# A change to a kernel

A Trainium2 kernel in raw Bass. Each change is traced through the code before it is run; then its result is given, and at the end why.

## The inputs

From the reference program:

~~~python
kernel_name = 'mk_gps_d2_gnn_r16_e8e491'
~~~

The reference program's inputs, by name, type and shape:

~~~text
x: float32 [625, 512]
src: int32 [10000]
dst: int32 [10000]
edge_type_2: int32 [10000]
L0_gnn_basis1: float32 [30, 512, 512]
L0_gnn_att1: float32 [2, 30]
L0_gnn_gate_w1: float32 [2, 512, 1]
L0_gnn_root1: float32 [512, 512]
L0_gnn_bias1: float32 [512]
L0_gnn_basis2: float32 [30, 512, 512]
L0_gnn_att2: float32 [2, 30]
L0_gnn_gate_w2: float32 [2, 512, 1]
L0_gnn_root2: float32 [512, 512]
L0_gnn_bias2: float32 [512]
L0_mix_kqv_w: float32 [512, 1536]
L0_mix_kqv_b: float32 [1536]
L0_mix_proj_w: float32 [512, 512]
L0_mix_proj_b: float32 [512]
L0_mix_n1_g: float32 [512]
L0_mix_n1_b: float32 [512]
L0_mix_n2_g: float32 [512]
L0_mix_n2_b: float32 [512]
L0_mix_mlp_w1: float32 [512, 512]
L0_mix_mlp_b1: float32 [512]
L0_mix_mlp_w2: float32 [512, 512]
L0_mix_mlp_b2: float32 [512]
L0_mix_w: float32 [256, 512]
L0_ffn_router_w: float32 [64, 512]
L0_ffn_w1: float32 [128, 512]
L0_ffn_b1: float32 [128]
L0_ffn_w2: float32 [512, 128]
L0_ffn_b2: float32 [512]
L1_gnn_norm1_g: float32 [512]
L1_gnn_norm1_b: float32 [512]
L1_gnn_norm2_g: float32 [512]
L1_gnn_norm2_b: float32 [512]
L1_gnn_W_conv: float32 [512, 512]
L1_gnn_b_conv: float32 [512]
L1_gnn_Wq: float32 [512, 512]
L1_gnn_Wk: float32 [512, 512]
L1_gnn_Wv: float32 [512, 512]
L1_gnn_Wo: float32 [512, 512]
L1_gnn_proj: float32 [256, 64]
L1_mix_w_qkv: float32 [1536, 512]
L1_mix_w_proj: float32 [512, 512]
L1_mix_b_proj: float32 [512]
L1_ffn_Wg: float32 [512, 8]
L1_ffn_bg: float32 [8]
L1_ffn_W1: float32 [8, 512, 2048]
L1_ffn_b1: float32 [8, 2048]
L1_ffn_W2: float32 [8, 2048, 512]
L1_ffn_b2: float32 [8, 512]
~~~

## The kernel

This version passes the check below. Parts that the changes do not touch are left out, as marked.

~~~python
import concourse.bass as bass
from concourse import mybir
from contextlib import ExitStack
N = 625
H = 512
NE = 10000
P = 125
TT = N // P
KT = H // 128
ET = NE // P
EP = ET // 2
NB = 30
M = 256
E0 = 64
CAP = 512
F0 = 128
E1, F1 = 8, 2048
HEADS, DH = 8, 64
NA = 128
HALF = ((0, 312), (312, 313))
ROW = TT * H
COLW = 626
SLOT = 2624
COLS = [("n1_g", 4), ("n1_b", 4), ("kq_b", 8), ("n2_g", 4), ("n2_b", 4), ("mlp_b1", 4), ("bias1", 4),
# ... lines 25 to 29 left out
NCOLS = _at
ROWS = {"v_b": 0, "proj_b": 1, "mlp_b2": 2, "bias2": 3, "ffn_b2": 4}
PSUM_ORDER = [("xnT", 5), ("hT", 5), ("rng", 1), ("A", 20),
              ("kq", 16), ("v", 5), ("wk", 3), ("xdk", 1), ("wq", 3), ("xdq", 1),
              ("qpT", 5), ("kptv", 2), ("ks", 1), ("D", 1), ("yT", 8), ("proj", 5), ("h2T", 5), ("m1", 8), ("m2", 5),
              ("gate1", 1), ("Z1", 16), ("h1T", 8), ("gate2", 1), ("h1r", 5), ("Z2", 16), ("o2", 5),
              ("xfT", 5), ("rt", 1), ("hf", 2), ("pos", 1), ("fy", 5),
              ("AnT", 7), ("xn2T", 5), ("xbr", 5), ("agg", 8), ("conv", 8),
              ("aq", 1), ("ak", 1), ("av", 1), ("ad", 1), ("uk", 4), ("uq", 4), ("kv", 3), ("qfT", 4),
              ("at", 2), ("atT", 1), ("ha", 1),
              ("xq", 8), ("xk", 5), ("xv", 5), ("xkv", 1), ("xo", 8), ("xp", 8), ("x3r", 5),
              ("xeT", 5), ("el", 1), ("en", 1), ("combT", 2), ("eb2", 5)]
TILE0, _at = {}, 0
for _n, _c in PSUM_ORDER:
    TILE0[_n] = _at
    _at += _c
ACT_READS = [("xnT", 5), ("hT", 5), ("A", 20), ("kq", 16), ("v", 5), ("xdk", 1), ("wk", 5), ("xdq", 1), ("wq", 5),
             ("qpT", 5), ("kptv", 2), ("ks", 1), ("yT", 8), ("proj", 5), ("h2T", 5), ("m1", 8), ("m2", 5),
             ("gate1", 1), ("Z1", 16), ("h1T", 8), ("gate2", 1), ("h1r", 5), ("Z2", 16), ("xfT", 5), ("hf", 2),
             ("AnT", 7), ("xn2T", 5), ("xbr", 5), ("agg", 8), ("conv", 8), ("aq", 1), ("ak", 1), ("av", 1), ("ad", 1),
             ("uk", 8), ("uq", 8), ("kv", 3), ("qfT", 4), ("atT", 1), ("ha", 1), ("xv", 5), ("xo", 8), ("xeT", 5),
             ("combT", 2)]
READ0, _at = {}, 0
for _n, _c in ACT_READS:
    READ0[_n] = _at
    _at += _c
def gps_two_layers(nc, I, out):
    f32, f16, i32 = mybir.dt.float32, mybir.dt.float16, mybir.dt.int32
    ALU, ACT, AX = mybir.AluOpType, mybir.ActivationFunctionType, mybir.AxisListType
    ctx = ExitStack()
    with ctx:
        def sb(name, shape, dt=f32):
            return ctx.enter_context(nc.sbuf_tensor(name, shape, dt))
        sems = {}
        def S(name):
            if name not in sems:
                sems[name] = ctx.enter_context(nc.semaphore(name))
            return sems[name]
        slot = [sb(f"slot{i}", [128, SLOT]) for i in range(8)]
        weights = sb("weights", [128, 20736])
        AT = sb("AT", [P, 2, TT, N])
        bank = [ctx.enter_context(nc.psum_tensor(f"bank{i}", [128, 512], f32)) for i in range(8)]
        ident = sb("ident", [128, 128])
        ones = sb("ones", [128, 128])
        tri = sb("tri", [P, P])
        tmp = sb("tmp", [128, 2, 512])
        zero = sb("zero", [1, 320], f16)
        cols = sb("cols", [128, NCOLS])
        att = sb("att", [128, 2, 2, NB])
        gate_w = sb("gate_w", [128, 2, KT, 2])
        eps = sb("eps", [128, 3])
        st = sb("st", [128, TT, 6])
        mv = sb("mv", [128, TT, 2])
        sd = sb("sd", [128, TT])
        rs = sb("rs", [128, TT])
        gates = sb("gates", [P, 2, TT, 2])
        edges = sb("edges", [P, 3, ET], i32)
        small = sb("small", [128, 1024])
        rng_i = sb("rng_i", [1, 16], i32)
        el_i = sb("el_i", [1, 16], i32)
        def row(s):
            return slot[s][0:P, 0:ROW].rearrange("p (j n) -> p j n", j=TT)
        def col(s):
            return slot[s][:, 0:KT * COLW].rearrange("p (k t) -> p k t", k=KT)
        def wmat(at, k=KT, n=H):
            return weights[:, at:at + k * n].rearrange("p (k n) -> p k n", k=k)
        def rowvec(name):
            return slot[7][0:P, ROWS[name] * H:(ROWS[name] + 1) * H]
        def colvec(name, k):
            return cols[:, COL_AT[name] + k:COL_AT[name] + k + 1]
        x, xn, xnT = row(0), row(1), col(2)
        basis = [wmat(2048 * u) for u in range(2)]
        wrel = [[wmat(4096 + 2048 * (2 * l + r)) for r in range(2)] for l in range(2)]
        kqv_w = wmat(12288, KT, 3 * H)
        proj_w, mlp_w1, mlp_w2 = wmat(12288), wmat(14336), wmat(16384)
        root = [wmat(12288), wmat(14336)]
        prm_w = wmat(18432, KT, M)
        ffn_rt, ffn_w1, ffn_w2 = wmat(19456, KT, E0), wmat(19712, KT, F0), weights[:, 20224:20736]
        Wq, Wk, Wv, Wo = wmat(0), wmat(2048), wmat(4096), wmat(6144)
        W_conv, w_proj2, w_qkv = wmat(8192), wmat(10240), wmat(12288, KT, 3 * H)
        projT = weights[:, 18432:18432 + M]
        Wg = wmat(18688, KT, E1)
        oh = weights[0:P, 8192:8192 + 1600].bitcast(f16)
        oh_src = [oh[:, 626 * u:626 * u + N] for u in range(2)]
        oh_dst = [oh[:, 1252 + 250 * u:1252 + 250 * u + 250] for u in range(2)]
        iota_src = oh[:, 1752:1752 + N]
        iota_dst = oh[:, 2378:2378 + 250]
        srcf = small[0:P, 0:ET]
        keyf = small[0:P, ET:ET * (1 + TT)].rearrange("p (j t) -> p j t", j=TT)
        dstf, relf = small[0:P, 480:560], small[0:P, 560:640]
        pres = tmp[0:P, 0, 0:TT * ET].rearrange("p (j t) -> p j t", j=TT)
        gez = tmp[0:P, 1, 0:TT * ET].rearrange("p (j t) -> p j t", j=TT)
        rg = small[0:1, 640:960]
        AT0 = AT[:, 0, :, :].rearrange("p j s -> p (j s)")
        AT1 = AT[:, 1, :, :].rearrange("p j s -> p (j s)")
        An = AT[:, 1, :, :]
        ew1 = [wmat(4096 * c) for c in range(4)]
        ew2 = [wmat(4096 * c + 2048) for c in range(4)]
        eb1 = sb("eb1", [128, E1 * F1 // 128])
        eb1_now = sb("eb1_now", [128, F1 // 128])
        eb2 = slot[7][0:E1, 512:1024]
        combT = slot[7][0:E1, 1024:1024 + N]
        aqT = slot[1][:, 0:512].rearrange("p (k t) -> p k t", k=KT)
        akT = slot[1][:, 512:1024].rearrange("p (k t) -> p k t", k=KT)
        sq_aq = slot[1][:, 1024:1536].rearrange("p (k t) -> p k t", k=KT)
        sq_ak = slot[1][:, 1536:2048].rearrange("p (k t) -> p k t", k=KT)
        haT = slot[1][:, 2048:2560].rearrange("p (k t) -> p k t", k=KT)
        qe = slot[3][:, 0:HEADS * M].rearrange("p (h m) -> p h m", h=HEADS)
        ke = slot[4][:, 0:HEADS * M].rearrange("p (h m) -> p h m", h=HEADS)
        qfT = slot[5][:, 0:HEADS * M].rearrange("p (h c t) -> p h c t", h=HEADS, c=2)
        v_aug = slot[7][:, 0:HEADS * (DH + 1)].rearrange("p (h d) -> p h d", h=HEADS)
        attn = slot[7][:, 520:1032]
        attnT = slot[7][:, 1032:1544].rearrange("p (k t) -> p k t", k=KT)
        kv_sb = slot[7][:, 1544:1544 + 1040].rearrange("p (g d) -> p g d", g=16)
        halfsum = sb("halfsum", [128, 2])
        kvb = slot[7][:, 0:512].rearrange("p (k e) -> p k e", k=KT)
        adiag = small[:, 16:32]
        amax_k, amax_kr, amax_q, abias_k, abias_q = (small[:, 32 + 8 * i:40 + 8 * i] for i in range(5))
        aden = small[:, 72:80]
        hb = col(3)
        comb = small[0:P, 128:128 + TT * E1].rearrange("p (j e) -> p j e", j=TT)
        kp = slot[4][0:P, 0:TT * M].rearrange("p (j m) -> p j m", j=TT)
        qp = slot[4][0:P, TT * M:2 * TT * M].rearrange("p (j m) -> p j m", j=TT)
        qpT = slot[6][:, 0:2 * COLW].rearrange("p (c t) -> p c t", c=2)
        kptvT = slot[6][:, 1252:1252 + 1024].rearrange("p (c n) -> p c n", c=2)
        xdk, xdq, ksum, rD = small[0:P, 960:965], small[0:P, 965:970], small[:, 970:972], small[0:P, 972:977]
        hfT = slot[3][:, 0:N]
        HEAD_ORDER = [0, 2, 1, 3, 4, 6, 5, 7]
        def ub(stage, h):
            at = HEAD_ORDER.index(h)
            return B(stage, at // 2)[:, M * (at % 2):M * (at % 2) + M]
        def table(s, i, e):
            return slot[s][0:P, TT * e * i:TT * e * (i + 1)].rearrange("p (j e) -> p j e", j=TT)
        rtp, eexp = table(6, 1, E0), small[0:P, 40:45]
        iota_e = sb("iota_e", [128, E0])
        def B(stage, n=0):
            return bank[(TILE0[stage] + n) % 8]
        freed = {}
        for name, count in PSUM_ORDER:
# ... lines 169 to 176 left out
        def filled(stage, count):
            return TILE0[stage] + count
        def claim(pe, stage, n=0):
            g = TILE0[stage] + n
            if g >= 8:
                name, value = freed[g - 8]
                if name in READ0:
                    pe.wait_ge(S("act_read"), READ0[name] + value)
                else:
                    pe.wait_ge(S(name + "_out"), value)
            return B(stage, n)
        block = ctx.enter_context(nc.Block())
        @block.sync
        def _(sp):
            def load(dst, src, name):
                sp.dma_start(dst, src).then_inc(S(name), 16)
            load(x, I["x"].rearrange("(j p) n -> p j n", p=P), "x_in")
            load(edges[:, :, :], I["edges"], "edges_in")
            load(att[:, :, :, :], I["att"].partition_broadcast(128), "att_in")
            for l in range(2):
                b = I[f"L0_gnn_basis{l + 1}"].rearrange("b (k p) n -> b p k n", p=128)
                done = S(f"w{l}_sum")
                for u in range(2):
                    if l == 1:
                        sp.wait_ge(S("w0_sum"), 4 * 14 + 2 * u + 2)
                    load(basis[u], b[u], f"basis_in{u}")
                with sp.Fori(1, NB // 2) as p:
                    for u in range(2):
                        sp.wait_ge(done, 4 * p + (2 * u - 2))
                        sp.dma_start(basis[u], b[bass.ds(2 * p + u, 1)].rearrange("o p k n -> (o p) k n")).then_inc(S(f"basis_in{u}"), 16)
            sp.wait_ge(S("w1_sum"), 4 * 15)
            load(Wq, I["L1_gnn_Wq"].rearrange("(k p) n -> p k n", p=128), "Wqkvo_in")
            load(Wk, I["L1_gnn_Wk"].rearrange("(k p) n -> p k n", p=128), "Wqkvo_in")
            sp.wait_ge(S("psum_full"), filled("h1T", 8))
            load(Wv, I["L1_gnn_Wv"].rearrange("(k p) n -> p k n", p=128), "Wqkvo_in")
            load(Wo, I["L1_gnn_Wo"].rearrange("(k p) n -> p k n", p=128), "Wqkvo_in")
            sp.wait_ge(S("psum_full"), filled("o2", 5))
            load(W_conv, I["L1_gnn_W_conv"].rearrange("(k p) n -> p k n", p=128), "Wconv_in")
            load(projT[0:64, :], I["projT"], "projT_in")
            load(projT[64:128, :], I["projT"], "projT_in")
            load(w_qkv, I["w_qkvT"].rearrange("(k p) n -> p k n", p=128), "wqkv_in")
            load(w_proj2, I["w_projT"].rearrange("(k p) n -> p k n", p=128), "wproj_in")
            load(Wg, I["L1_ffn_Wg"].rearrange("(k p) n -> p k n", p=128), "Wg_in")
            load(small[0:P, 0:E1], I["L1_ffn_bg"].partition_broadcast(P), "Wg_in")
            load(eb1[:, :], I["eb1"], "eb_in")
            sp.wait_ge(S("psum_full"), filled("ha", 1))
            load(eb2, I["L1_ffn_b2"], "eb_in")
            sp.wait_ge(S("elist"), 1)
            sp.wait_ge(S("psum_full"), filled("xp", 8))
            n_act = sp.value_load(el_i[0:1, 8:9], min_val=2, max_val=E1)
            w1v = I["L1_ffn_W1"].rearrange("e (k p) f -> e p k f", p=128)
            w2v = I["L1_ffn_W2"].rearrange("e (f p) n -> e p f n", p=128)
            def load_chunk(e, c):
                sp.dma_start(ew1[c], w1v[bass.ds(e, 1), :, :, 512 * c:512 * c + 512].rearrange("o p k f -> (o p) k f")).then_inc(S(f"ew_in{c}"), 16)
                sp.dma_start(ew2[c], w2v[bass.ds(e, 1), :, 4 * c:4 * c + 4, :].rearrange("o p f n -> (o p) f n")).then_inc(S(f"ew_in{c}"), 16)
            e = sp.value_load(el_i[0:1, 0:1], min_val=0, max_val=E1 - 1)
            for c in range(4):
                load_chunk(e, c)
            with sp.Fori(0, n_act - 1) as it:
                e = sp.value_load(el_i[0:1, bass.ds(it + 1, 1)], min_val=0, max_val=E1 - 1)
                for c in range(4):
                    sp.wait_ge(S("y_mm"), 16 * it + 4 * c + 5)
                    load_chunk(e, c)
            sp.wait_ge(S("result"), 1)
            sp.dma_start(out.rearrange("(j p) n -> p j n", p=P), x).then_inc(S("stored"), 16)
            sp.wait_ge(S("stored"), 16)
        @block.gpsimd
        def _(pool):
            step = [0]
            def link(ins):
                step[0] += 1
                ins.then_inc(S("pool_step"), 1)
                pool.wait_ge(S("pool_step"), step[0])
            link(pool.memset(ident[:, :], 0.0))
            link(pool.memset(ones[:, :], 1.0))
            link(pool.memset(zero[:, :], 0.0))
            link(pool.memset(halfsum[:, :], 0.5))
            link(pool.memset(eps[:, 0:1], 1e-5))
            link(pool.memset(eps[:, 1:2], 1e-3))
            link(pool.memset(eps[:, 2:3], -0.5))
            link(pool.affine_select(out=ident[:, :], in_=ident[:, :], compare_op=ALU.not_equal, fill=1.0,
                                    base=0, pattern=[[-1, 128]], channel_multiplier=1))
            link(pool.affine_select(out=tri[:, :], in_=ones[0:P, 0:P], compare_op=ALU.is_gt, fill=0.0,
                                    base=0, pattern=[[1, P]], channel_multiplier=-1))
            link(pool.affine_select(out=halfsum[:, 0:1], in_=halfsum[:, 0:1], compare_op=ALU.is_ge, fill=0.0,
                                    base=63, pattern=[[0, 1]], channel_multiplier=-1))
            link(pool.affine_select(out=halfsum[:, 1:2], in_=halfsum[:, 1:2], compare_op=ALU.is_ge, fill=0.0,
                                    base=-64, pattern=[[0, 1]], channel_multiplier=1))
            link(pool.iota(iota_src, pattern=[[1, N]], base=0, channel_multiplier=0, allow_small_or_imprecise_dtypes=True))
            link(pool.iota(iota_e[:, :], pattern=[[1, E0]], base=0, channel_multiplier=0, allow_small_or_imprecise_dtypes=True))
            pool.iota(iota_dst, pattern=[[1024, 2], [1, P]], base=0, channel_multiplier=0,
                      allow_small_or_imprecise_dtypes=True).then_inc(S("consts"), 1)
            pool.wait_ge(S("rows_in"), 16 * len(ROWS))
            for j in range(TT):
                pool.wait_ge(S("act_read"), READ0["v"] + j + 1)
                pool.tensor_tensor(row(3)[:, j, :], row(3)[:, j, :], rowvec("v_b"), ALU.add).then_inc(S("vrow"), 1)
            pool.wait_ge(S("vrow"), 5)
            pool.wait_ge(S("psum_full"), filled("kptv", 2))
            for j in range(TT):
                pool.tensor_tensor(row(3)[:, j, :], row(3)[:, j, :], rowvec("proj_b"), ALU.add).then_inc(S("vb"), 1)
            for j in range(TT):
                pool.wait_ge(S("act_read"), READ0["proj"] + j + 1)
                pool.wait_ge(S("vb"), j + 1)
                pool.tensor_tensor(row(4)[:, j, :], row(4)[:, j, :], row(3)[:, j, :], ALU.add).then_inc(S("y_row"), 1)
            link(pool.tensor_tensor(rowvec("mlp_b2"), rowvec("mlp_b2"), rowvec("bias2"), ALU.add))
            pool.wait_ge(S("xn_row"), 5)
            for j in range(TT):
                link(pool.tensor_tensor(x[:, j, :], x[:, j, :], rowvec("mlp_b2"), ALU.add))
            pool.wait_ge(S("y_row"), 5)
            for j in range(TT):
                pool.tensor_tensor(x[:, j, :], x[:, j, :], row(4)[:, j, :], ALU.add).then_inc(S("x_y"), 1)
            for j in range(TT):
                pool.wait_ge(S("act_read"), READ0["m2"] + j + 1)
                pool.wait_ge(S("x_y"), j + 1)
                pool.tensor_tensor(x[:, j, :], x[:, j, :], row(5)[:, j, :], ALU.add).then_inc(S("x_mix"), 1)
            pool.wait_ge(S("psum_full"), filled("Z2", 16))
            pool.tensor_tensor(AT0, AT0, AT1, ALU.add).then_inc(S("A_sum"), 1)
            pool.wait_ge(S("act_read"), READ0["ak"] + 1)
            pool.tensor_tensor(sq_ak, akT, akT, ALU.mult).then_inc(S("a_sq"), 1)
            pool.wait_ge(S("act_read"), READ0["aq"] + 1)
            pool.tensor_tensor(sq_aq, aqT, aqT, ALU.mult).then_inc(S("a_sq"), 1)
            pool.wait_ge(S("kmax"), 1)
            pool.partition_all_reduce(amax_kr, amax_k, 128, bass.bass_isa.ReduceOp.max).then_inc(S("kmax_all"), 1)
        @block.scalar
        def _(act):
            def load(dst, src, name):
                act.dma_start(dst, src).then_inc(S(name), 16)
            step = [0]
            def link(ins):
                step[0] += 1
                ins.then_inc(S("act_step"), 1)
                act.wait_ge(S("act_step"), step[0])
            def sqrt_for(n, e):
                act.wait_ge(S("ln_var"), n + 1)
                act.activation(sd[:, :] if e == 2 else sd[0:P, :], mv[0:P, :, 1:2].rearrange("p j o -> p (j o)"), ACT.Sqrt,
                               bias=eps[0:P, e:e + 1]).then_inc(S("ln_std"), 1)
            def copy_out(stage, n, dst, src, func=ACT.Copy, **kw):
                act.wait_ge(S("psum_full"), filled(stage, n + 1))
                act.activation(dst, src, func, **kw).then_inc(S("act_read"), 1)
            def transposed(stage, dst):
                for j in range(TT):
                    copy_out(stage, j, dst[:, :, P * j:P * j + P], B(stage, j)[:, 0:KT * P].rearrange("p (k t) -> p k t", k=KT))
# ... lines 319 to 352 left out
            def exps(w, xd, dst, xdv):
                copy_out(xd, 0, xdv, B(xd)[0:P, 0:TT])
                act.wait_ge(S("act_read"), READ0[xd] + 1)
                for j in range(TT):
                    act.wait_ge(S("psum_full"), filled(w, j // 2 + 1))
                    act.activation(dst[:, j, :], B(w, j // 2)[0:P, M * (j % 2):M * (j % 2) + M], ACT.Exp,
                                   bias=xdv[:, j:j + 1]).then_inc(S("act_read"), 1)
# ... lines 360 to 394 left out
            for j in range(TT):
                for r in range(2):
                    act.activation(row(3 + r)[:, j, :], xn[:, j, :], ACT.Copy, scale=gates[:, 0, j, r:r + 1]).then_inc(S("xg1"), 1)
            act.wait_ge(S("x_mix"), 5)
            for l, (Z, last) in enumerate((("Z1", "h1T"), ("Z2", "o2"))):
# ... lines 400 to 438 left out
            SC = float(DH) ** -0.25
# ... lines 440 to 456 left out
            for n in range(8 + TT):
                act.wait_ge(S("xmin"), n + 1)
                w = HALF[n % 2][1] if n < 8 else H
                t = tmp[:, n % 2, 0:w] if n < 8 else tmp[0:P, n % 2, 0:w]
                act.activation(t, t, ACT.Exp).then_inc(S("xexp"), 1)
            for j in range(TT):
                copy_out("xv", j, row(5)[:, j, :], B("xv", j)[0:P, :])
            for n in range(8):
                m, (a, w) = n // 2, HALF[n % 2]
                copy_out("xo", n, col(1)[:, m, a:a + w], B("xo", n)[:, 0:w])
            act.wait_ge(S("bn_var"), 2)
            act.activation(sd[:, 0:KT], mv[:, 0:KT, 1:2].rearrange("p j o -> p (j o)"), ACT.Sqrt, bias=eps[:, 0:1]).then_inc(S("bn_std"), 1)
            sqrt_for(5, 0)
            transposed("xeT", col(2))
            act.wait_ge(S("el_sub"), 1)
            act.activation(eexp, eexp, ACT.Exp).then_inc(S("el_exp"), 1)
            act.wait_ge(S("elist"), 1)
            act.wait_ge(S("eb_in"), 32)
            for n in range(2):
                w = (500, 125)[n]
                copy_out("combT", n, combT[:, 500 * n:500 * n + w], B("combT", n)[0:E1, 0:w])
            n_act = act.value_load(el_i[0:1, 8:9], min_val=2, max_val=E1)
            with act.Fori(0, n_act) as it:
                e = act.value_load(el_i[0:1, bass.ds(it, 1)], min_val=0, max_val=E1 - 1)
                act.wait_ge(S("eh_out"), 32 * it + 1)
                act.wait_ge(S("eb_in"), 32)
                act.activation(eb1_now[:, :], eb1[:, bass.ds(16 * e, 16)], ACT.Copy).then_inc(S("eb1_now"), 1)
                act.wait_ge(S("eb1_now"), it + 1)
                for f in range(16):
                    if f < 4:
                        act.wait_ge(S("y_mm"), 16 * it + 1)
                    else:
                        act.wait_ge(S("y_mm"), 16 * it + f - 2)
                    for hf in range(2):
                        a, w = HALF[hf]
                        n = 2 * f + hf
                        act.wait_ge(S("eh_mm"), 32 * it + n + 1)
                        act.activation(hb[:, f % 4, a:a + w], bank[5 + n % 3][:, 0:w], ACT.Silu,
                                       bias=eb1_now[:, f:f + 1]).then_inc(S("eh_out"), 1)
        @block.vector
        def _(dve):
            step = [0]
            def link(ins):
                step[0] += 1
                ins.then_inc(S("dve_step"), 1)
                dve.wait_ge(S("dve_step"), step[0])
            norms = [0]
            def layernorm(src, dst, name, wait=None):
                for j in range(TT):
                    if wait:
# ... lines 507 to 515 left out
                for j in range(TT):
                    dve.tensor_scalar(dst[:, j, :], src[:, j, :], mv[0:P, j, 0:1], rs[0:P, j:j + 1],
                                      ALU.subtract, ALU.mult).then_inc(S(name), 1)
            bns = [0]
            def batchnorm(src, dst, gain, name):
# ... lines 521 to 531 left out
                for k in range(KT):
                    dve.tensor_scalar(dst[:, k, 0:N], src[:, k, 0:N], mv[:, k, 0:1], rs[:, k:k + 1],
                                      ALU.subtract, ALU.mult).then_inc(S(name), 1)
            def bc(v, e):
                return v.unsqueeze(2).to_broadcast([P, TT, e])
            def iota_bc(e):
                return iota_e[0:P, 0:e].unsqueeze(1).to_broadcast([P, TT, e])
            def top_two(val, e, tables, best, low):
                eq, hot = tables[0], tables[1:3]
                idx = small[0:P, 20:25]
                for i in range(2):
                    link(dve.tensor_reduce(best[i], val, AX.X, ALU.max))
                    link(dve.tensor_tensor(eq, val, bc(best[i], e), ALU.is_equal))
                    link(dve.scalar_tensor_tensor(eq, eq, -float(e), iota_bc(e), ALU.mult, ALU.add))
                    link(dve.tensor_reduce(idx, eq, AX.X, ALU.min))
                    link(dve.tensor_tensor(hot[i], eq, bc(idx, e), ALU.is_equal))
                    if i == 0:
                        link(dve.scalar_tensor_tensor(tables[3], hot[0], -low, val, ALU.mult, ALU.add))
                        val = tables[3]
# ... lines 551 to 598 left out
            def sum_bases(l, p0, p1):
                done = S(f"w{l}_sum")
                if p0 == 0:
                    if l == 0:
                        dve.wait_ge(S("att_in"), 16)
                    for u in range(2):
                        dve.wait_ge(S(f"basis_in{u}"), 16 * (15 * l + 1))
                        for r in range(2):
                            if u == 0:
                                dve.tensor_scalar(wrel[l][r], basis[u], att[:, l, r, 0:1], None, ALU.mult).then_inc(done, 1)
                            else:
                                dve.wait_ge(done, r + 1)
# ... lines 611 to 622 left out
            dve.wait_ge(S("psum_full"), filled("D", 1))
            dve.tensor_scalar(rD, B("D")[0:P, 0:TT], 256e-8, None, ALU.add).then_inc(S("D_out"), 1)
            dve.wait_ge(S("D_out"), 1)
            dve.reciprocal(rD, rD).then_inc(S("rD"), 1)
# ... lines 627 to 636 left out
            T = [table(6, i, E0) for i in range(8)]
# ... lines 638 to 641 left out
            link(dve.tensor_reduce(b1, T[0], AX.X, ALU.max))
            dve.tensor_tensor(T[1], T[0], bc(b1, E0), ALU.subtract).then_inc(S("rt_sub"), 1)
            dve.wait_ge(S("rt_exp"), 1)
            link(dve.tensor_reduce(s1, T[1], AX.X, ALU.add))
# ... lines 646 to 652 left out
            pos = B("pos")[0:P, 0:TT * E0].rearrange("p (j e) -> p j e", j=TT)
            dve.tensor_scalar(T[2], pos, float(CAP) - 0.5, None, ALU.is_lt).then_inc(S("pos_out"), 1)
            dve.wait_ge(S("pos_out"), 1)
            link(dve.tensor_tensor(T[2], T[2], T[1], ALU.mult))
# ... lines 657 to 669 left out
            for j in range(TT):
                dve.tensor_scalar(AT[:, 0, j, :], AT[:, 0, j, :], deg[:, j:j + 1], None, ALU.mult).then_inc(S("A_mean"), 1)
            layernorm(x, row(1), "xn2_row", wait="x2")
            dve.memset(v_aug[:, :, DH:DH + 1], 1.0).then_inc(S("v_ones"), 1)
# ... lines 674 to 681 left out
            dve.wait_ge(S("act_read"), READ0["ad"] + 1)
            dve.scalar_tensor_tensor(abias_k, adiag[:, 8:16], -1.0, amax_kr, ALU.mult, ALU.subtract).then_inc(S("kbias"), 1)
            for n in range(4):
                dve.wait_ge(S("psum_full"), filled("uq", n + 1))
                h = HEAD_ORDER[2 * n]
                ins = dve.tensor_reduce(amax_q[:, h:h + 3:2], B("uq", n)[:, :].rearrange("p (h m) -> p h m", h=2), AX.X, ALU.max)
            link(ins)
            dve.scalar_tensor_tensor(abias_q, adiag[:, 0:8], -1.0, amax_q, ALU.mult, ALU.subtract).then_inc(S("qbias"), 1)
            dve.wait_ge(S("act_read"), READ0["uk"] + 8)
            dve.tensor_scalar(ke, ke, 1.0 / 16, 1e-6, ALU.mult, ALU.add).then_inc(S("kf"), 1)
# ... lines 692 to 709 left out
            def phi_tile(n):
                if n < 8:
                    a, w = HALF[n % 2]
                    return B("xq", n)[:, 0:w], tmp[:, n % 2, 0:w], col(3)[:, n // 2, a:a + w]
                return B("xk", n - 8)[0:P, :], tmp[0:P, n % 2, :], row(4)[:, n - 8, :]
            def phi_min(n):
                name, at = ("xq", n) if n < 8 else ("xk", n - 8)
                dve.wait_ge(S("psum_full"), filled(name, at + 1))
                if n >= 2:
                    dve.wait_ge(S("xq_out" if n - 2 < 8 else "xk_out"), n - 1 if n - 2 < 8 else n - 9)
                src, t, _ = phi_tile(n)
                dve.tensor_scalar(t, src, 0.0, None, ALU.min).then_inc(S("xmin"), 1)
            phi_min(0)
            for n in range(8 + TT):
# ... lines 724 to 726 left out
                src, t, dst = phi_tile(n)
                dve.scalar_tensor_tensor(dst, src, 0.0, t, ALU.max, ALU.add).then_inc(S("xq_out" if n < 8 else "xk_out"), 1)
            dve.wait_ge(S("psum_full"), filled("xkv", 1))
            dve.wait_ge(S("kvb_zero"), 1)
            kvp = B("xkv")[:, :].rearrange("p (k e) -> p k e", k=KT)
            SCALE = float(DH) ** -0.5
            dve.tensor_scalar(kvb[0:64, :, 0:64], kvp[0:64, :, 0:64], SCALE, None, ALU.mult)
            dve.tensor_scalar(kvb[64:128, :, 64:128], kvp[64:128, :, 64:128], SCALE, None, ALU.mult).then_inc(S("xkv_out"), 1)
            bsum = small[:, 990:994]
            link(dve.tensor_tensor(bsum, cols[:, COL_AT["b_proj"]:COL_AT["b_proj"] + KT], cols[:, COL_AT["b2n"]:COL_AT["b2n"] + KT], ALU.add))
            batchnorm(col(6), col(6), "g2", "bn2")
            dve.wait_ge(S("bn2"), 4)
            for n in range(8):
                m, (a, w) = n // 2, HALF[n % 2]
                dve.wait_ge(S("psum_full"), filled("xp", n + 1))
                dve.scalar_tensor_tensor(col(6)[:, m, a:a + w], B("xp", n)[:, 0:w], bsum[:, m:m + 1], col(6)[:, m, a:a + w],
# ... lines 743 to 747 left out
            U = [table(6, i, E1) for i in range(6)]
            dve.wait_ge(S("psum_full"), filled("el", 1))
            dve.wait_ge(S("Wg_in"), 32)
            dve.tensor_tensor(U[0], B("el")[0:P, 0:TT * E1].rearrange("p (j e) -> p j e", j=TT),
                              small[0:P, 0:E1].unsqueeze(1).to_broadcast([P, TT, E1]), ALU.add).then_inc(S("el_out"), 1)
            dve.wait_ge(S("el_out"), 1)
            top_two(U[0], E1, [U[1], U[2], U[3], U[4]], [b1, b2], 1e30)
            link(dve.tensor_tensor(U[4], U[2], U[3], ALU.add))
            sel = U[5].rearrange("p j e -> p (j e)")[:, 0:E1]
            dve.tensor_reduce(sel, U[4].rearrange("p j e -> p e j"), AX.X, ALU.add).then_inc(S("selected"), 1)
            dve.tensor_tensor(eexp, b2, b1, ALU.subtract).then_inc(S("el_sub"), 1)
            dve.wait_ge(S("el_exp"), 1)
            link(dve.tensor_scalar(s1, eexp, 1.0, None, ALU.add))
            link(dve.reciprocal(s1, s1))
            link(dve.tensor_tensor(b2, s1, eexp, ALU.mult))
            link(dve.tensor_tensor(U[2], U[2], bc(s1, E1), ALU.mult))
            link(dve.tensor_tensor(U[3], U[3], bc(b2, E1), ALU.mult))
            dve.tensor_tensor(comb, U[2], U[3], ALU.add).then_inc(S("comb"), 1)
            for i, name in enumerate(("y_mm", "eh_out", "x4")):
                dve.memset(small[0:1, 1020 + i:1021 + i], 0.0).then_inc(S(name), 1)
            dve.wait_ge(S("psum_full"), filled("en", 1))
            act1, key1, srt = small[0:1, 800:808], small[0:1, 808:816], small[0:1, 816:824]
            dve.tensor_scalar(act1, B("en")[0:1, 0:E1], 0.5, None, ALU.is_ge).then_inc(S("en_out"), 1)
            dve.wait_ge(S("en_out"), 1)
            link(dve.scalar_tensor_tensor(key1, iota_e[0:1, 0:E1], -float(E1), act1, ALU.add, ALU.mult))
            link(dve.tensor_scalar(key1, key1, -1.0, None, ALU.mult))
            link(dve.max(srt, key1))
            link(dve.tensor_scalar(srt, srt, -1.0, float(E1), ALU.mult, ALU.add))
            link(dve.tensor_scalar(srt, srt, float(E1 - 1), None, ALU.min))
            link(dve.tensor_copy(el_i[0:1, 0:8], srt))
            link(dve.tensor_reduce(key1[:, 0:1], act1, AX.X, ALU.add))
            dve.tensor_copy(el_i[0:1, 8:9], key1[:, 0:1]).then_inc(S("elist"), 1)
            dve.wait_ge(S("elist"), 1)
            for j in range(TT):
                dve.wait_ge(S("psum_full"), filled("eb2", j + 1))
                dve.tensor_tensor(x[:, j, :], B("eb2", j)[0:P, :], x[:, j, :], ALU.add).then_inc(S("eb2_out"), 1)
            dve.wait_ge(S("eb2_out"), 5)
            n_act = dve.value_load(el_i[0:1, 8:9], min_val=2, max_val=E1)
            with dve.Fori(0, n_act) as it:
                e = dve.value_load(el_i[0:1, bass.ds(it, 1)], min_val=0, max_val=E1 - 1)
                dve.wait_ge(S("y_mm"), 16 * it + 17)
                dve.wait_ge(S("x4"), TT * it + 1)
                for j in range(TT):
                    dve.scalar_tensor_tensor(x[:, j, :], bank[j][0:P, :], comb[:, j, bass.ds(e, 1)], x[:, j, :],
                                             ALU.mult, ALU.add).then_inc(S("x4"), 1)
            dve.wait_ge(S("x4"), TT * n_act + 1)
            dve.memset(small[0:1, 1019:1020], 0.0).then_inc(S("result"), 1)
        @block.tensor
        def _(pe):
            def group(out, pairs):
                for i, (a, b) in enumerate(pairs):
                    ins = pe.matmul(out, a, b, start=i == 0, stop=i == len(pairs) - 1)
                return ins
            def to_cols(stage, src, ready, n=TT, free=P):
                for j in range(n):
                    bk = claim(pe, stage, j)
                    pe.wait_ge(S(ready), j + 1)
                    for k in range(KT):
                        ins = pe.transpose(bk[:, P * k:P * k + P], src[:, j, 128 * k:128 * k + 128], ident[0:P, 0:P])
                    ins.then_inc(S("psum_full"), 1)
            def to_rows(stage, src):
                for j in range(TT):
                    bk = claim(pe, stage, j)
                    for k in range(KT):
                        ins = pe.transpose(bk[0:P, 128 * k:128 * k + 128], src[:, k, P * j:P * j + P], ident[:, :])
                    ins.then_inc(S("psum_full"), 1)
            def cols_out(stage, w, at, act_in, tiles=KT, n0=0, k_in=KT):
                for m in range(tiles):
                    for hf, (a, wd) in enumerate(HALF):
                        n = n0 + 2 * m + hf
                        bk = claim(pe, stage, n)
                        group(bk[:, 0:wd], [(w[:, k, at + 128 * m:at + 128 * m + 128], act_in[:, k, a:a + wd])
                                            for k in range(k_in)]).then_inc(S("psum_full"), 1)
            def rows_out(stage, act_in, w, at=0, k_in=KT, width=H):
                for j in range(TT):
                    bk = claim(pe, stage, j)
                    group(bk[0:P, 0:width], [(act_in[:, k, P * j:P * j + P], w[:, k, at:at + width])
                                             for k in range(k_in)]).then_inc(S("psum_full"), 1)
            def small_rows(stage, act_in, w, width):
                bk = claim(pe, stage)
                for j in range(TT):
                    ins = group(bk[0:P, width * j:width * j + width], [(act_in[:, k, P * j:P * j + P], w[:, k, :]) for k in range(KT)])
                ins.then_inc(S("psum_full"), 1)
# ... lines 831 to 834 left out
            pe.wait_ge(S("presence"), 1)
            group(bk[0:1, 0:TT * ET], [(ones[0:P, 0:1], pres.rearrange("p j t -> p (j t)"))]).then_inc(S("psum_full"), 1)
            pe.wait_ge(S("ranges"), 1)
            for j in range(TT):
# ... lines 839 to 858 left out
            def features(w, xd, srcT, squares, ready):
                for j in range(TT):
                    if j % 2 == 0:
                        bk = claim(pe, w, j // 2)
                    ins = group(bk[0:P, M * (j % 2):M * (j % 2) + M], [(srcT[:, k, P * j:P * j + P], prm_w[:, k, :]) for k in range(KT)])
                    if j % 2 == 1 or j == TT - 1:
                        ins.then_inc(S("psum_full"), 1)
                bk = claim(pe, xd)
                pe.wait_ge(S(ready), 1)
                for j in range(TT):
                    ins = group(bk[0:P, j:j + 1], [(squares[:, k, P * j:P * j + P], eps[:, 2:3]) for k in range(KT)])
                ins.then_inc(S("psum_full"), 1)
# ... lines 871 to 882 left out
            for c in range(2):
                bk = claim(pe, "kptv", c)
                group(bk[:, :], [(kp[:, j, 128 * c:128 * c + 128], row(3)[:, j, :]) for j in range(TT)]).then_inc(S("psum_full"), 1)
            bk = claim(pe, "ks")
            for c in range(2):
# ... lines 888 to 907 left out
            def neighbours(stage):
                for n in range(16):
                    r, m, (a, w) = n // 8, n // 2 % 4, HALF[n % 2]
                    bk = claim(pe, stage, n)
                    group(bk[:, 0:w], [(row(3 + r)[:, j, 128 * m:128 * m + 128], AT[:, r, j, a:a + w]) for j in range(TT)])\
                        .then_inc(S("psum_full"), 1)
# ... lines 914 to 944 left out
            cols_out("hf", ffn_w1, 0, col(2), tiles=1)
# ... lines 946 to 950 left out
            ins.then_inc(S("psum_full"), 1)
            pe.wait_ge(S("act_read"), READ0["hf"] + 2)
            for j in range(TT):
                bk = claim(pe, "fy", j)
                group(bk[0:P, :], [(hfT[:, P * j:P * j + P], ffn_w2)]).then_inc(S("psum_full"), 1)
            pe.wait_ge(S("A_mean"), 5)
            for n in range(7):
# ... lines 958 to 967 left out
            for n in range(8):
                m, (a, w) = n // 2, HALF[n % 2]
                bk = claim(pe, "agg", n)
                group(bk[:, 0:w], [(row(4)[:, i, 128 * m:128 * m + 128], An[:, i, a:a + w]) for i in range(TT)]).then_inc(S("psum_full"), 1)
            pe.wait_ge(S("act_read"), READ0["agg"] + 8)
            pe.wait_ge(S("Wconv_in"), 16)
# ... lines 974 to 980 left out
            bk = claim(pe, "av")
            group(bk[:, :], [(col(2)[:, k, 0:NA], Wv[:, k, :]) for k in range(KT)]).then_inc(S("psum_full"), 1)
            bk = claim(pe, "ad")
            pe.wait_ge(S("a_sq"), 2)
# ... lines 985 to 1043 left out
            for n in range(8):
                m, (a, w) = n // 2, HALF[n % 2]
                bk = claim(pe, "xo", n)
                group(bk[:, 0:w], [(kvb[:, m, :], col(3)[:, m, a:a + w])]).then_inc(S("psum_full"), 1)
            pe.wait_ge(S("act_read"), READ0["xo"] + 8)
            pe.wait_ge(S("wproj_in"), 16)
            cols_out("xp", w_proj2, 0, col(1))
            pe.wait_ge(S("xp_out"), 8)
            to_rows("x3r", col(6))
            to_cols("xeT", row(1), "xe_row")
            pe.wait_ge(S("act_read"), READ0["xeT"] + 5)
            pe.wait_ge(S("Wg_in"), 32)
            small_rows("el", col(2), Wg, E1)
            bk = claim(pe, "en")
            pe.wait_ge(S("selected"), 1)
            group(bk[0:1, 0:E1], [(ones[0:P, 0:1], table(6, 5, E1).rearrange("p j e -> p (j e)")[:, 0:E1])]).then_inc(S("psum_full"), 1)
            pe.wait_ge(S("comb"), 1)
            for n in range(2):
                bk = claim(pe, "combT", n)
                for j in ((0, 1, 2, 3), (4,))[n]:
                    ins = pe.transpose(bk[0:E1, P * (j % 4):P * (j % 4) + P], comb[:, j, :], ident[0:P, 0:P])
                ins.then_inc(S("psum_full"), 1)
            pe.wait_ge(S("act_read"), READ0["combT"] + 2)
            pe.wait_ge(S("eb_in"), 32)
            for j in range(TT):
                bk = claim(pe, "eb2", j)
                group(bk[0:P, :], [(combT[:, P * j:P * j + P], eb2)]).then_inc(S("psum_full"), 1)
            pe.wait_ge(S("eb2_out"), 5)
            pe.wait_ge(S("elist"), 1)
            n_act = pe.value_load(el_i[0:1, 8:9], min_val=2, max_val=E1)
            with pe.Fori(0, n_act) as it:
                def output(f):
                    pe.wait_ge(S("eh_out"), 32 * it + 2 * f + 3)
                    for j in range(TT):
                        ins = pe.matmul(bank[j][0:P, :], hb[:, f % 4, P * j:P * j + P], ew2[f // 4][:, f % 4, :],
                                        start=f == 0, stop=f == 15)
                    ins.then_inc(S("y_mm"), 1)
                for f in range(16):
                    if f % 4 == 0:
                        pe.wait_ge(S(f"ew_in{f // 4}"), 32 * it + 32)
                    for hf, (a, w) in enumerate(HALF):
                        n = 2 * f + hf
                        pe.wait_ge(S("eh_out"), 32 * it + max(n - 2, 0) + 1)
                        group(bank[5 + n % 3][:, 0:w], [(ew1[f // 4][:, k, 128 * (f % 4):128 * (f % 4) + 128], col(2)[:, k, a:a + w])
                                                        for k in range(KT)]).then_inc(S("eh_mm"), 1)
                    if f == 1:
                        pe.wait_ge(S("x4"), TT * it + 1)
                    if f:
                        output(f - 1)
                output(15)
_COLS = {"n1_g": "L0_mix_n1_g", "n1_b": "L0_mix_n1_b", "n2_g": "L0_mix_n2_g", "n2_b": "L0_mix_n2_b", "mlp_b1": "L0_mix_mlp_b1",
         "bias1": "L0_gnn_bias1", "ffn_b1": "L0_ffn_b1", "b_conv": "L1_gnn_b_conv", "g1": "L1_gnn_norm1_g", "b1n": "L1_gnn_norm1_b",
         "g2": "L1_gnn_norm2_g", "b2n": "L1_gnn_norm2_b", "b_proj": "L1_mix_b_proj"}
_PLAIN = ["x", "L0_gnn_basis1", "L0_gnn_basis2", "L0_gnn_root1", "L0_gnn_root2", "L0_mix_kqv_w",
          "L0_mix_proj_w", "L0_mix_mlp_w1", "L0_mix_mlp_w2", "L1_gnn_Wq", "L1_gnn_Wk", "L1_gnn_Wv", "L1_gnn_Wo", "L1_gnn_W_conv",
          "L1_ffn_Wg", "L1_ffn_bg", "L1_ffn_W1", "L1_ffn_W2", "L1_ffn_b2"]
def kernel(**inputs):
    import numpy as _np
    import concourse.bacc as _bacc
    from concourse import mybir as _mybir
    from concourse.bass_utils import run_bass_kernel_spmd as _run
    g = {k: _np.asarray(v) for k, v in inputs.items()}
    laid = {name: g[name] for name in _PLAIN}
# ... lines 1107 to 1124 left out
    for name, a in laid.items():
        arrays["in_" + name] = _np.ascontiguousarray(a)
        aps[name] = nc.dram_tensor("in_" + name, a.shape, _mybir.dt.from_np(a.dtype), kind="ExternalInput").ap()
    out = nc.dram_tensor("out_0", (N, H), _mybir.dt.float32, kind="ExternalOutput").ap()
# ... lines 1129 to 1132 left out
~~~

## The check

Each version is built for the chip and then run in the instruction-level simulator with its race detector on. The run must end, and the outputs must be finite and agree with the reference within bounds. A version can fail by a data race, a semaphore race, a deadlock, NaN or inf, wrong values, a read of memory that it has not written, or a refusal by the build. The simulator fills memory that was never written with NaN and refuses most reads of bytes that still belong to an earlier tile. The race detector takes semaphore waits and drains, with what follows from them, as order. Queue order serves between TensorE's matmuls and transposes, except in the row-tile case below; on another engine it does not order a compute instruction's write after an earlier compute instruction's read, whatever the distance. It also counts as data races, when nothing orders them, two engines on one PSUM bank and 32-partition quadrant, reads included; two matmuls from different row tiles of one tiling mode into one bank and quadrant; and two Pool instructions in which different Q7 cores both read or both write the same 16 partitions, the cores being counted from each operand's start partition. A wait on an engine's compute instruction covers its earlier compute instructions. Most reads of SBUF or PSUM bytes last written under another tensor's name are refused, padding included.

## Change 1, to the kernel above

~~~diff
--- before.py
+++ after.py
@@ -54,7 +54,7 @@
     READ0[_n] = _at
     _at += _c
 def gps_two_layers(nc, I, out):
-    f32, f16, i32 = mybir.dt.float32, mybir.dt.float16, mybir.dt.int32
+    f32, f16, i32, f32r = mybir.dt.float32, mybir.dt.float16, mybir.dt.int32, mybir.dt.float32r
     ALU, ACT, AX = mybir.AluOpType, mybir.ActivationFunctionType, mybir.AxisListType
     ctx = ExitStack()
     with ctx:
@@ -65,9 +65,8 @@
             if name not in sems:
                 sems[name] = ctx.enter_context(nc.semaphore(name))
             return sems[name]
-        slot = [sb(f"slot{i}", [128, SLOT]) for i in range(8)]
-        weights = sb("weights", [128, 20736])
-        AT = sb("AT", [P, 2, TT, N])
+        slot = [None] * 8
+        slot[0], slot[7] = sb("slot0", [128, SLOT]), sb("slot7", [128, SLOT])
         bank = [ctx.enter_context(nc.psum_tensor(f"bank{i}", [128, 512], f32)) for i in range(8)]
         ident = sb("ident", [128, 128])
         ones = sb("ones", [128, 128])
@@ -87,6 +86,20 @@
         small = sb("small", [128, 1024])
         rng_i = sb("rng_i", [1, 16], i32)
         el_i = sb("el_i", [1, 16], i32)
+        with ExitStack() as before:
+            def sb_before(name, shape, dt=f32):
+                return before.enter_context(nc.sbuf_tensor(name, shape, dt))
+            for i in range(1, 7):
+                slot[i] = sb_before(f"slot{i}", [128, SLOT])
+            AT = sb_before("AT", [P, 2, TT, N])
+            weights = sb_before("weights", [128, 20736])
+        sb("_slots12", [128, 2 * SLOT])
+        xe_hi, xe_lo = (sb(name, [128, KT, COLW], f32r) for name in ("xe_hi", "xe_lo"))
+        sb("_slots56", [128, 4 * SLOT - 2 * KT * COLW])
+        hid_hi, hid_lo = (sb(name, [128, 4, COLW], f32r) for name in ("hid_hi", "hid_lo"))
+        sb("_rest_of_AT", [128, 2 * TT * N - 8 * COLW])
+        sb("_raw_chunks", [128, 8192])
+        ew_hi, ew_lo = (sb(name, [128, 2, 2048], f32r) for name in ("ew_hi", "ew_lo"))
         def row(s):
             return slot[s][0:P, 0:ROW].rearrange("p (j n) -> p j n", j=TT)
         def col(s):
@@ -123,8 +136,14 @@
         AT0 = AT[:, 0, :, :].rearrange("p j s -> p (j s)")
         AT1 = AT[:, 1, :, :].rearrange("p j s -> p (j s)")
         An = AT[:, 1, :, :]
-        ew1 = [wmat(4096 * c) for c in range(4)]
-        ew2 = [wmat(4096 * c + 2048) for c in range(4)]
+        def raw1(c):
+            return wmat(2048 * (c % 4), KT, 256)
+        def raw2(c):
+            return wmat(2048 * (c % 4) + 1024, 2, H)
+        def w1_half(t, f):
+            return t[:, f // 2 % 2, 0:1024].rearrange("p (k f) -> p k f", k=KT)[:, :, 128 * (f % 2):128 * (f % 2) + 128]
+        def w2_half(t, f):
+            return t[:, f // 2 % 2, 1024 + H * (f % 2):1024 + H * (f % 2) + H]
         eb1 = sb("eb1", [128, E1 * F1 // 128])
         eb1_now = sb("eb1_now", [128, F1 // 128])
         eb2 = slot[7][0:E1, 512:1024]
@@ -146,7 +165,7 @@
         adiag = small[:, 16:32]
         amax_k, amax_kr, amax_q, abias_k, abias_q = (small[:, 32 + 8 * i:40 + 8 * i] for i in range(5))
         aden = small[:, 72:80]
-        hb = col(3)
+        hid = col(5)
         comb = small[0:P, 128:128 + TT * E1].rearrange("p (j e) -> p j e", j=TT)
         kp = slot[4][0:P, 0:TT * M].rearrange("p (j m) -> p j m", j=TT)
         qp = slot[4][0:P, TT * M:2 * TT * M].rearrange("p (j m) -> p j m", j=TT)
@@ -227,15 +246,18 @@
             w1v = I["L1_ffn_W1"].rearrange("e (k p) f -> e p k f", p=128)
             w2v = I["L1_ffn_W2"].rearrange("e (f p) n -> e p f n", p=128)
             def load_chunk(e, c):
-                sp.dma_start(ew1[c], w1v[bass.ds(e, 1), :, :, 512 * c:512 * c + 512].rearrange("o p k f -> (o p) k f")).then_inc(S(f"ew_in{c}"), 16)
-                sp.dma_start(ew2[c], w2v[bass.ds(e, 1), :, 4 * c:4 * c + 4, :].rearrange("o p f n -> (o p) f n")).then_inc(S(f"ew_in{c}"), 16)
+                w1c, w2c = raw1(c), raw2(c)
+                sp.dma_start(w1c, w1v[bass.ds(e, 1), :, :, 256 * c:256 * c + 256].rearrange("o p k f -> (o p) k f")).then_inc(S(f"ew_in{c % 4}"), 16)
+                sp.dma_start(w2c, w2v[bass.ds(e, 1), :, 2 * c:2 * c + 2, :].rearrange("o p f n -> (o p) f n")).then_inc(S(f"ew_in{c % 4}"), 16)
             e = sp.value_load(el_i[0:1, 0:1], min_val=0, max_val=E1 - 1)
-            for c in range(4):
+            for c in range(8):
+                if c >= 4:
+                    sp.wait_ge(S("ew_split"), c - 3)
                 load_chunk(e, c)
             with sp.Fori(0, n_act - 1) as it:
                 e = sp.value_load(el_i[0:1, bass.ds(it + 1, 1)], min_val=0, max_val=E1 - 1)
-                for c in range(4):
-                    sp.wait_ge(S("y_mm"), 16 * it + 4 * c + 5)
+                for c in range(8):
+                    sp.wait_ge(S("ew_split"), 8 * it + c + 5)
                     load_chunk(e, c)
             sp.wait_ge(S("result"), 1)
             sp.dma_start(out.rearrange("(j p) n -> p j n", p=P), x).then_inc(S("stored"), 16)
@@ -297,6 +319,9 @@
             pool.tensor_tensor(sq_aq, aqT, aqT, ALU.mult).then_inc(S("a_sq"), 1)
             pool.wait_ge(S("kmax"), 1)
             pool.partition_all_reduce(amax_kr, amax_k, 128, bass.bass_isa.ReduceOp.max).then_inc(S("kmax_all"), 1)
+            pool.wait_ge(S("psum_full"), filled("xo", 8))
+            link(pool.memset(xe_hi[:, :, N:COLW].bitcast(f32), 0.0))
+            pool.memset(xe_lo[:, :, N:COLW].bitcast(f32), 0.0).then_inc(S("x_pad"), 1)
         @block.scalar
         def _(act):
             def load(dst, src, name):
@@ -471,7 +496,9 @@
             act.wait_ge(S("el_sub"), 1)
             act.activation(eexp, eexp, ACT.Exp).then_inc(S("el_exp"), 1)
             act.wait_ge(S("elist"), 1)
-            act.wait_ge(S("eb_in"), 32)
+            act.wait_ge(S("x_pad"), 1)
+            act.wait_ge(S("act_read"), READ0["xeT"] + 5)
+            act.activation(xe_hi[:, :, 0:N], col(2)[:, :, 0:N], ACT.Copy).then_inc(S("xe_high"), 1)
             for n in range(2):
                 w = (500, 125)[n]
                 copy_out("combT", n, combT[:, 500 * n:500 * n + w], B("combT", n)[0:E1, 0:w])
@@ -482,16 +509,19 @@
                 act.wait_ge(S("eb_in"), 32)
                 act.activation(eb1_now[:, :], eb1[:, bass.ds(16 * e, 16)], ACT.Copy).then_inc(S("eb1_now"), 1)
                 act.wait_ge(S("eb1_now"), it + 1)
+                def split_chunk(c):
+                    act.wait_ge(S(f"ew_in{c % 4}"), 64 * it + 32 * (c // 4) + 32)
+                    act.wait_ge(S("y_mm"), 16 * it + max(2 * c - 2, 0) + 1 if c else 16 * it + 1)
+                    act.activation(ew_hi[:, c % 2, :], weights[:, 2048 * (c % 4):2048 * (c % 4) + 2048], ACT.Copy).then_inc(S("ew_high"), 1)
                 for f in range(16):
-                    if f < 4:
-                        act.wait_ge(S("y_mm"), 16 * it + 1)
-                    else:
-                        act.wait_ge(S("y_mm"), 16 * it + f - 2)
+                    if f % 2 == 0:
+                        split_chunk(f // 2)
                     for hf in range(2):
-                        a, w = HALF[hf]
+                        a, w = ((0, 312), (312, 314))[hf]
                         n = 2 * f + hf
+                        act.wait_ge(S("hid_split"), 16 * it + max(f - 3, 0) + 1)
                         act.wait_ge(S("eh_mm"), 32 * it + n + 1)
-                        act.activation(hb[:, f % 4, a:a + w], bank[5 + n % 3][:, 0:w], ACT.Silu,
+                        act.activation(hid[:, f % 4, a:a + w], bank[5 + n % 3][:, 0:w], ACT.Silu,
                                        bias=eb1_now[:, f:f + 1]).then_inc(S("eh_out"), 1)
         @block.vector
         def _(dve):
@@ -763,8 +793,8 @@
             link(dve.tensor_tensor(U[2], U[2], bc(s1, E1), ALU.mult))
             link(dve.tensor_tensor(U[3], U[3], bc(b2, E1), ALU.mult))
             dve.tensor_tensor(comb, U[2], U[3], ALU.add).then_inc(S("comb"), 1)
-            for i, name in enumerate(("y_mm", "eh_out", "x4")):
-                dve.memset(small[0:1, 1020 + i:1021 + i], 0.0).then_inc(S(name), 1)
+            for i, name in enumerate(("y_mm", "eh_out", "x4", "hid_split")):
+                dve.memset(small[0:1, 1015 + i:1016 + i], 0.0).then_inc(S(name), 1)
             dve.wait_ge(S("psum_full"), filled("en", 1))
             act1, key1, srt = small[0:1, 800:808], small[0:1, 808:816], small[0:1, 816:824]
             dve.tensor_scalar(act1, B("en")[0:1, 0:E1], 0.5, None, ALU.is_ge).then_inc(S("en_out"), 1)
@@ -782,9 +812,23 @@
                 dve.wait_ge(S("psum_full"), filled("eb2", j + 1))
                 dve.tensor_tensor(x[:, j, :], B("eb2", j)[0:P, :], x[:, j, :], ALU.add).then_inc(S("eb2_out"), 1)
             dve.wait_ge(S("eb2_out"), 5)
+            dve.wait_ge(S("xe_high"), 1)
+            dve.tensor_tensor(xe_lo[:, :, 0:N], col(2)[:, :, 0:N], xe_hi[:, :, 0:N].bitcast(f32), ALU.subtract).then_inc(S("xe_low"), 1)
             n_act = dve.value_load(el_i[0:1, 8:9], min_val=2, max_val=E1)
             with dve.Fori(0, n_act) as it:
                 e = dve.value_load(el_i[0:1, bass.ds(it, 1)], min_val=0, max_val=E1 - 1)
+                for f in range(16):
+                    if f % 2 == 0:
+                        c = f // 2
+                        dve.wait_ge(S("ew_high"), 8 * it + c + 1)
+                        dve.tensor_tensor(ew_lo[:, c % 2, :], weights[:, 2048 * (c % 4):2048 * (c % 4) + 2048],
+                                          ew_hi[:, c % 2, :].bitcast(f32), ALU.subtract).then_inc(S("ew_split"), 1)
+                    dve.wait_ge(S("y_mm"), 16 * it + max(f - 3, 0) + 1)
+                    dve.wait_ge(S("eh_out"), 32 * it + 2 * f + 3)
+                    dve.tensor_copy(hid_hi[:, f % 4, :], hid[:, f % 4, :]).then_inc(S("hid_high"), 1)
+                    dve.wait_ge(S("hid_high"), 16 * it + f + 1)
+                    dve.tensor_tensor(hid_lo[:, f % 4, :], hid[:, f % 4, :], hid_hi[:, f % 4, :].bitcast(f32),
+                                      ALU.subtract).then_inc(S("hid_split"), 1)
                 dve.wait_ge(S("y_mm"), 16 * it + 17)
                 dve.wait_ge(S("x4"), TT * it + 1)
                 for j in range(TT):
@@ -1070,22 +1114,26 @@
                 group(bk[0:P, :], [(combT[:, P * j:P * j + P], eb2)]).then_inc(S("psum_full"), 1)
             pe.wait_ge(S("eb2_out"), 5)
             pe.wait_ge(S("elist"), 1)
+            pe.wait_ge(S("xe_low"), 1)
             n_act = pe.value_load(el_i[0:1, 8:9], min_val=2, max_val=E1)
             with pe.Fori(0, n_act) as it:
                 def output(f):
-                    pe.wait_ge(S("eh_out"), 32 * it + 2 * f + 3)
+                    pe.wait_ge(S("hid_split"), 16 * it + f + 2)
                     for j in range(TT):
-                        ins = pe.matmul(bank[j][0:P, :], hb[:, f % 4, P * j:P * j + P], ew2[f // 4][:, f % 4, :],
-                                        start=f == 0, stop=f == 15)
+                        hh, hl = (t[:, f % 4, P * j:P * j + P] for t in (hid_hi, hid_lo))
+                        products = ((hh, w2_half(ew_hi, f)), (hh, w2_half(ew_lo, f)), (hl, w2_half(ew_hi, f)))
+                        for i, (a, b) in enumerate(products):
+                            ins = pe.matmul(bank[j][0:P, :], a, b, start=f == 0 and i == 0, stop=f == 15 and i == 2)
                     ins.then_inc(S("y_mm"), 1)
                 for f in range(16):
-                    if f % 4 == 0:
-                        pe.wait_ge(S(f"ew_in{f // 4}"), 32 * it + 32)
-                    for hf, (a, w) in enumerate(HALF):
+                    if f % 2 == 0:
+                        pe.wait_ge(S("ew_split"), 8 * it + f // 2 + 1)
+                    for hf, (a, w) in enumerate(((0, 312), (312, 314))):
                         n = 2 * f + hf
                         pe.wait_ge(S("eh_out"), 32 * it + max(n - 2, 0) + 1)
-                        group(bank[5 + n % 3][:, 0:w], [(ew1[f // 4][:, k, 128 * (f % 4):128 * (f % 4) + 128], col(2)[:, k, a:a + w])
-                                                        for k in range(KT)]).then_inc(S("eh_mm"), 1)
+                        wh, wl = w1_half(ew_hi, f), w1_half(ew_lo, f)
+                        group(bank[5 + n % 3][:, 0:w], [(wt[:, k, :], xt[:, k, a:a + w]) for k in range(KT)
+                                                        for wt, xt in ((wh, xe_hi), (wh, xe_lo), (wl, xe_hi))]).then_inc(S("eh_mm"), 1)
                     if f == 1:
                         pe.wait_ge(S("x4"), TT * it + 1)
                     if f:
~~~

### Trace

1. The hunks in order:
 - A dtype name `f32r`.
 - `slot` becomes a list: slots 0 and 7 are allocated first, without `weights` and `AT`.
 - A nested `ExitStack` `before` allocates slot1..slot6, `AT` and `weights`. After it closes, fillers and `xe_hi/xe_lo`, `hid_hi/hid_lo`, `ew_hi/ew_lo` are allocated.
 - `raw1/raw2` and `w1_half/w2_half` replace `ew1/ew2`. `hid = col(5)` replaces `hb = col(3)`.
 - SP loads eight 256-wide chunks, throttled by `ew_split`.
 - Pool clears one pad column of `xe_hi/xe_lo` (`x_pad`).
 - ACT writes `xe_hi` and the chunk high parts, and waits on `hid_split`.
 - DVE seeds `hid_split`, makes the low parts, and splits the hidden tile.
 - PE uses three products per term and waits on `ew_split`, `hid_split` and `xe_low`.

2. Address map, in fp32 words from the start of slot1. Inside `before`: slots 1..6 take 6 × 2624 = 15744, AT takes 2 × 5 × 625 = 6250 (to 21994), and weights takes 20736 (to about 42730). Leaving the block frees all of them, since a tensor is deallocated when its context exits, and the next tensors reuse the range.
 - `_slots12`: 0..5248.
 - `xe_hi`: 5248..7752; `xe_lo`: 7752..10256. These lie in slots 3 and 4.
 - `_slots56`: 10496 − 5008 = 5488 words, to 15744.
 - `hid_hi/hid_lo`: 15744..20752, inside AT. `_rest_of_AT`: 1242 words, to 21994.
 - `_raw_chunks`: 8192, to about 30186.
 - `ew_hi`: about 30186..34282; `ew_lo`: about 34282..38378.
 So `ew_hi/ew_lo` are weights columns 8192..16384, as the fillers intend.

3. What is allocated next? The code order after the fillers is `eb1 = sb("eb1", [128, E1 * F1 // 128])` (128 words), `eb1_now` (16), `halfsum = sb("halfsum", [128, 2])`, and `iota_e = sb("iota_e", [128, E0])` (64). No filler covers the remaining weights columns 16384..20736 before them. They therefore follow `ew_lo`, at weights columns about 16384..16512, 16512..16528, 16528..16530 and 16530..16594, give or take padding. Before the change they stood after everything, clear of `weights`. Could padding carry them past weights? That would need 4352 words, far more than any padding of these small tensors.

4. Does anything live use those weights columns? `kqv_w = wmat(12288, KT, 3 * H)` spans 12288 + 4 × 1536 = 18432. `mlp_w2 = wmat(16384)` spans 16384..18432. `w_qkv` again spans 12288..18432. All three cover the four small tensors. The views were made inside `before`, but their handles are still used throughout the program, so this is a true overlap.

5. Early effect. Pool writes `link(pool.memset(halfsum[:, :], 0.5))`, two `affine_select`s on halfsum, and `link(pool.iota(iota_e[:, :], ...))` at the start, with no waits on any DMA. The load of `kqv_w` is among left-out lines, probably on the ACT queue, so its waits are not shown. Nothing in the passing program needed a wait between that load and halfsum or iota_e, because the tensors were disjoint. A DMA and Pool writing the same columns with no order between them is a race.

6. Printed evidence, independent of the hidden load. SP, after one wait on `filled("o2", 5)`, issues `load(w_qkv, ..., "wqkv_in")` and later `load(eb1[:, :], I["eb1"], "eb_in")`. No wait stands between them. Both write weights columns 16384..16512 (w_qkv's k=2 block begins at 15360 and contains them). The Trainium skill's DMA page states that two DMAs on one queue are not ordered in their writes, and that only a completion semaphore orders them. This is a write-write race on every schedule.

7. A second consequence is that `top_two` in layer 0 reads `iota_bc(e)`, hence iota_e. By then `kqv_w` and `mlp_w2` must have been loaded and used by the mixer (`kq`, `m2` come before `rt` in PSUM order). Those loads put weight data over iota_e under the name `weights`, so that read would be refused if the run got so far. The unordered writes at the start come before it in time.

8. The rest, briefly. PE chunk wait: `ew_split >= 8*it + f//2 + 1`; f=0 needs 1, f=8 needs 5, f=15 has 8 of the trip. SP loads c=4 after `ew_split` 1, and in trip 0 of the loop c=0 after 5, when chunk 4 (same raw slot) has been split. The counts match.

9. ACT's `split_chunk(c)`: c=3 waits `y_mm >= 16*it + 5`, which is output(3) done once the seed is counted. Chunk 1 covers f=2 and 3, so its buffer is released. For `ew_in`: c=0 waits 32 in trip 0, c=4 waits 64; per trip each semaphore gains 64. Can the two loads for c=4 start early and fill the wait for c=0? They wait for `ew_split` 1, which follows ACT's use of c=0, so no.

10. Hidden split. ACT for f=4 waits `hid_split >= 2`, which is the seed plus f=0 split. DVE for f=4 waits `y_mm >= 2`, output(0) done. PE output(f) waits `hid_split >= 16*it + f + 2`, the seed plus f+1 splits. Is there a cycle? ACT at chunk c=1 (f=2) waits `y_mm >= 1`, the seed. At c=2 it waits `16*it + 3`: output(1), which PE issues after the f=2 hidden matmuls; those need chunk 1 and `eh_out`, all earlier. No cycle closes.

11. Operand shapes. HALF's second width becomes 314, an even count, and 312 + 314 = 626 = COLW; the pad column of xe is zeroed by Pool after the last `xo` matmul, so it is written under the new name. `hid[:, f, :]` of 626 words is fully written by ACT in slot5 before DVE reads it. PSUM banks 0..4 for y and 5..7 for the hidden tile are unchanged.

12. Seeds. The memsets move to `small[0:1, 1015..1018]`, clear of 1019, so four seeds cost nothing.

13. Ranking. The layout fault governs: eb1, eb1_now, halfsum and iota_e fall in live `weights` columns. The earliest probable clash is Pool's start-up writes against the layer-0 weight load, an unordered pair; the printed SP pair of step 6 is certain as well. A refused read of iota_e under the wrong name is the rival, met if the hidden load happens to be ordered after Pool. The forecast is failure by a data race.

Verdict before the run: it fails with a data race (chance of passing: 6 in 100).

### Result

The version failed with a data race.

~~~text
RaceCondition: Single-core race (core 0)
WRITE(halfsum) without proper synchronization with prior op WRITE(weights) that updates kqv_in to 16, but this WRITE only waited on kqv_in >= 0. The prior op is SDMA packets on HWDGE queue of Activation (qActDynamicHW) engines 0,1,2,3,4,5,6,7,8,9,10,11,12,13,14,15 (#1 on engine 0).
Prior Instruction I-474 : ACT DMACopy out=[dt.float32@weights_set+12288:[[20736, 128], [1536, 4], [1, 1536]]] in=[dt.float32@in_L0_mix_kqv_w_set:[[1536, 128], [196608, 4], [1, 1536]]] queue=qActDynamicHW mode=Copy oob_is_err=True cce_op=AluOpType.bypass single_packet=False ant_dge_precooked=True  update:S[kqv_in]+=16
Current Instruction I-369 :  PL Memset wait:S[pool_step]>=3 out=[dt.float32@halfsum_set:[[2, 128], [1, 2]]] mode=Const constant=1056964608  update:S[pool_step]++1
~~~

## Trying a fix

Steps 3 to 5 found it: `halfsum`, about column 16528 of `weights`, lies inside the ACT load I-474 (12288 to 18432), and Pool's memset I-369 waits only on `pool_step`. Reserving the last 20736 - 16384 = 4352 words moves all four tensors clear.

~~~diff
--- before.py
+++ after.py
@@ -101,4 +101,5 @@
         sb("_raw_chunks", [128, 8192])
         ew_hi, ew_lo = (sb(name, [128, 2, 2048], f32r) for name in ("ew_hi", "ew_lo"))
+        sb("_rest_of_weights", [128, 4352])
         def row(s):
             return slot[s][0:P, 0:ROW].rearrange("p (j n) -> p j n", j=TT)
~~~

The fillers and split buffers now end where `weights` ended, about 42730 words after the start of slot1, so `eb1`, `eb1_now`, `halfsum` and `iota_e` share no byte with a weight load. The space total returns to that of the passing kernel, so it should fit. The counts of `ew_split`, `y_mm` and `hid_split` agree across trips. What remains is a fault in the f32r operands or a left-out use of slots 3 to 5 that the early race hid. Chance of passing: 85 in 100.

The patched version passed the check.

The run confirms that the reservation cures the overlap: the build fits and the simulator reports no race, though the patched version was not run on a chip. The patch adds no wait and undoes no line of the change. It gives up only the reuse of the last 4352 words. It also parts the `w_qkv` and `eb1` loads of step 6, so no other place needs mending. The feared faults did not appear.

## Why change 1 failed

The rule, from the check, is that a write needs a wait or a drain, or what follows from them, that orders it after an earlier write to the same bytes by another engine or by a DMA. Before the change `weights` stayed allocated to the end of the kernel, so the four small tensors lay clear of it and needed no such order.

A chip would be harmed: the Trainium skill's overview calls unsynchronised access to one memory a real hazard, and here a weight or a constant is lost (not run on a chip).

The trace in hindsight. Steps 2 to 5 decided it, and their numbers hold, but step 4 is wrong to say that the views "were made inside `before`": only the tensors are allocated there. `wmat` and the views `kqv_w`, `mlp_w2` and `w_qkv` are made after the block closes, from the handle `weights`. The overlap does not depend on it. Step 11 is wrong to say that the second width of `HALF` becomes 314: `HALF` is unchanged, and only the two loops over the hidden tile, on ACT and on PE, use `((0, 312), (312, 314))` in its place.

Step 5 guessed the left-out load to be "probably on the ACT queue"; the message confirms that. The second race of step 6 and the refused read of step 7 were not reached, and step 7 rested on load order in left-out lines. The patched version has neither, since the filler moves all four tensors. The counts of steps 8 to 12 concern lines that the failing run did not report; the patched version keeps them and passed in the simulator.

To carry over. When tensors are freed early so that new ones can reuse their bytes, add up the fillers to the very end of the freed range and list every allocation made after them, since a later small tensor can land in bytes whose old views are still live.
